# A change to a kernel

A Trainium2 kernel in raw Bass. Each change is traced through the code before it is run; then its result is given, and at the end why.

## The inputs

From the reference program:

~~~python
kernel_name = 'mk_vit_tower_cls_d2_tok_img1024_r4_51289d'
~~~

The reference program's inputs, by name, type and shape:

~~~text
x: float32 [4, 1, 512, 256]
cls_tok: float32 [1, 1, 256]
L0_tok_w_qkv: float32 [768, 256]
L0_tok_b_qkv: float32 [768]
L0_tok_w_out: float32 [256, 256]
L0_tok_b_out: float32 [256]
L0_attn_wq_w: float32 [256, 256]
L0_attn_wq_b: float32 [256]
L0_attn_wk_w: float32 [256, 256]
L0_attn_wk_b: float32 [256]
L0_attn_wv_w: float32 [256, 256]
L0_attn_wv_b: float32 [256]
L0_attn_wo_w: float32 [256, 256]
L0_attn_wo_b: float32 [256]
L0_ffn_moe_router: float32 [256, 8]
L0_ffn_moe_w13: float32 [8, 256, 1024]
L0_ffn_moe_w2: float32 [8, 512, 256]
L1_attn_Wq: float32 [256, 256]
L1_attn_bq: float32 [256]
L1_attn_Wk: float32 [256, 256]
L1_attn_bk: float32 [256]
L1_attn_Wv: float32 [256, 256]
L1_attn_bv: float32 [256]
L1_attn_Wo: float32 [256, 256]
L1_attn_bo: float32 [256]
L1_ffn_gate_wi: float32 [256, 1024]
L1_ffn_gate_bi: float32 [1024]
L1_ffn_gate_wo: float32 [1024, 256]
L1_ffn_gate_bo: float32 [256]
L1_ffn_exp_wi: float32 [8, 256, 1024]
L1_ffn_exp_bi: float32 [8, 1024]
L1_ffn_exp_wo: float32 [8, 1024, 256]
L1_ffn_exp_bo: float32 [8, 256]
~~~

## The kernel

This version passes the check below. Parts that the changes do not touch are left out, as marked.

~~~python
from contextlib import ExitStack, contextmanager
import numpy as np
import concourse.bass as bass
from concourse import mybir
F32 = mybir.dt.float32
BF16 = mybir.dt.bfloat16
U32 = mybir.dt.uint32
I32 = mybir.dt.int32
ALU = mybir.AluOpType
ACT = mybir.ActivationFunctionType
AX_X = mybir.AxisListType.X
P = 128
B = 4
S = 512
D = 256
DC = D // P
NH = 16
HD = D // NH
NQ = S // P
NT = B * NQ
G = 4
HG = NH // G
STRIP = 32
SPLIT = 3
Q_RUNS = ((0, 3, 1), (1, 2, 1), (2, 1, 1))
K_RUNS = ((2, 1, 3), (1, 1, 2), (0, 1, 1))
PARTS = 6
NLOADS = len(Q_RUNS) + len(K_RUNS)
E = 8
EPS = 1e-5
MASKED = -1e30
TAKEN = -3e38
K_TOP = 32
TILES = (2 * (NT * P + B) - E) // P + E
UNROLL = 4
SURE_TILES = 2 * (NT * P + B) // P // UNROLL * UNROLL
NOWHERE = 1 << 16
MOE_HIDDEN = 512
HIDDEN = 1024
SELU_ALPHA = 1.6732632423543772
SELU_SCALE = 1.0507009873554805
QSCALE = 1.0 / float(np.sqrt(HD))
# ... lines 43 to 48 stand in the diff
        self.nc, self.stack = nc, stack
        self.stage_sems = []
        self.fetched = self.sem(stack, "fetched")
        self.fetches = 0
    @contextmanager
    def stage(self):
        with ExitStack() as st:
            yield st
        sems, self.stage_sems = self.stage_sems, []
        self.nc.clear_and_free_semaphores(sems)
        self.nc.all_engine_barrier()
    def fetch(self, eng, pairs):
        for dst, src in pairs:
            eng.dma_start(dst, src).then_inc(self.fetched, 16)
        self.fetches += len(pairs)
    def sbuf(self, stack, name, shape, dt):
        return stack.enter_context(self.nc.sbuf_tensor(name, shape, dt))
    def psum(self, stack, name, shape, dt=F32):
        return stack.enter_context(self.nc.psum_tensor(name, shape, dt))
    def sem(self, stack, name):
        sem = self.nc.alloc_semaphore(name)
        if stack is not self.stack:
            self.stage_sems.append(sem)
        return sem
def constants(c):
    nc = c.nc
    c.ident = c.sbuf(c.stack, "ident", [P, P], F32)
    c.ident_bf = c.sbuf(c.stack, "ident_bf", [P, P], BF16)
    c.mask_qk = c.sbuf(c.stack, "mask_qk", [P, P], BF16)
    c.mask_kq = c.sbuf(c.stack, "mask_kq", [P, P], BF16)
    c.pick_cls = c.sbuf(c.stack, "pick_cls", [B, B, P], F32)
    c.before = c.sbuf(c.stack, "before", [P, P], BF16)
    c.ones_bf = c.sbuf(c.stack, "ones_bf", [P, P], BF16)
    c.iota_e = c.sbuf(c.stack, "iota_e", [P, E], F32)
    c.iota_t = c.sbuf(c.stack, "iota_t", [P, TILES], F32)
    c.steps = c.sbuf(c.stack, "steps", [P, NT + 1], F32)
    c.valid = c.sbuf(c.stack, "valid", [P, NT + 1], F32)
    c.zeros = zeros = c.sbuf(c.stack, "zeros", [P, 1, D], F32)
    c.xs_clear = c.sem(c.stack, "xs_clear")
    with c.stage() as st:
        filled = c.sem(st, "const_filled")
        with nc.Block() as block:
            @block.gpsimd
            def _(pool):
                pool.memset(c.ident[:, :], 0.0).then_inc(filled, 1)
                pool.memset(c.ident_bf[:, :], 0.0).then_inc(filled, 1)
                pool.memset(c.mask_qk[:, :], 0.0).then_inc(filled, 1)
                pool.memset(c.mask_kq[:, :], 0.0).then_inc(filled, 1)
                pool.memset(c.pick_cls[:, :, :], 0.0).then_inc(filled, 1)
                pool.wait_ge(filled, 5)
                for ident in (c.ident, c.ident_bf):
                    pool.affine_select(out=ident[:, :], in_=ident[:, :], compare_op=ALU.not_equal, fill=1.0,
                                       base=0, pattern=[[-1, P]], channel_multiplier=1).then_inc(filled, 1)
                pool.affine_select(out=c.mask_qk[:, :], in_=c.mask_qk[:, :], compare_op=ALU.is_ge, fill=MASKED,
                                   base=0, pattern=[[-1, P]], channel_multiplier=1).then_inc(filled, 1)
                pool.affine_select(out=c.mask_kq[:, :], in_=c.mask_kq[:, :], compare_op=ALU.is_ge, fill=MASKED,
                                   base=0, pattern=[[1, P]], channel_multiplier=-1).then_inc(filled, 1)
                pool.affine_select(out=c.pick_cls[:, :, :], in_=c.pick_cls[:, :, :], compare_op=ALU.not_equal,
                                   fill=1.0, base=0, pattern=[[-1, B], [0, P]],
                                   channel_multiplier=1).then_inc(filled, 1)
                pool.wait_ge(filled, 10)
                pool.memset(zeros[:, :, :], 0.0).then_inc(filled, 1)
                pool.memset(c.before[:, :], 1.0).then_inc(filled, 1)
                pool.memset(c.ones_bf[:, :], 1.0).then_inc(filled, 1)
                pool.memset(c.valid[:, :], 1.0).then_inc(filled, 1)
                pool.iota(c.iota_e[:, :], pattern=[[1, E]], base=0, channel_multiplier=0,
                          allow_small_or_imprecise_dtypes=True).then_inc(filled, 1)
                pool.iota(c.iota_t[:, :], pattern=[[1, TILES]], base=0, channel_multiplier=0,
                          allow_small_or_imprecise_dtypes=True).then_inc(filled, 1)
                pool.iota(c.steps[:, :], pattern=[[P, NT + 1]], base=0, channel_multiplier=0,
                          allow_small_or_imprecise_dtypes=True).then_inc(filled, 1)
                pool.wait_ge(filled, 17)
                pool.affine_select(out=c.before[:, :], in_=c.before[:, :], compare_op=ALU.is_gt, fill=0.0,
                                   base=0, pattern=[[1, P]], channel_multiplier=-1).then_inc(filled, 1)
                pool.affine_select(out=c.valid[:, NT:NT + 1], in_=c.valid[:, NT:NT + 1], compare_op=ALU.is_ge,
                                   fill=0.0, base=B - 1, pattern=[[0, 1]], channel_multiplier=-1).then_inc(filled, 1)
                pool.wait_ge(filled, 19)
# ... lines 126 to 131 stand in the diff
        self.loaded = [c.sem(c.stack, f"{tag}_loaded{i}") for i in range(G)]
        self.v_loaded = [c.sem(c.stack, f"{tag}_v_loaded{i}") for i in range(G)]
def load_parts(sp, dst, parts, runs, loaded):
    at = 0
    for part, n, times in runs:
        rows = slice(at * HD, (at + n * times) * HD)
        src = parts[part:part + n].rearrange("i d h t -> (i d) h t")
        if times > 1:
            src = parts[part:part + 1].broadcast_to([times, HD, HG, dst.shape[2]])
        sp.dma_start(dst[rows, :, :], src).then_inc(loaded, 16)
        at += n * times
def load_queries(sp, c, b, g, q, loaded):
    load_parts(sp, q, c.qd[b, g], Q_RUNS, loaded)
def load_keys(sp, c, b, g, k, loaded):
    load_parts(sp, k, c.kd[k.shape[2]][b, g], K_RUNS, loaded)
# ... lines 147 to 164 stand in the diff
            plain = c.sbuf(st, f"{tag}_plain", [P, 2, S], F32)
        ps = c.psum(st, f"{tag}_ps", [P, 2, S])
        ps_rot = c.psum(st, f"{tag}_ps_rot", [P, 2, S])
        ps_v = c.psum(st, f"{tag}_ps_v", [P, 2, S])
        ps_c = c.psum(st, f"{tag}_ps_c", [P, 2, S])
        cls_mm = c.sem(st, f"{tag}_cls_mm")
        cls_done = c.sem(st, f"{tag}_cls_done")
        tables = c.sem(st, f"{tag}_tables")
        qk_mm = c.sem(st, f"{tag}_qk_mm")
        full_ok = c.sem(st, f"{tag}_full_ok")
        turn_ok = c.sem(st, f"{tag}_turn_ok")
        hi_ok = c.sem(st, f"{tag}_hi_ok")
# ... lines 177 to 188 stand in the diff
            return slice(0 if cls and k // 2 == 1 else 1, S + 1)
        @block.sync
        def _(sp):
            for i in range(4):
                sp.sem_inc(stored[i], 16)
            for b in range(B):
                for k in range(4):
                    which, gg = k // 2, k % 2
                    dst = (c.qd, c.kd[S + 1 if cls else S])[which]
                    sp.wait_ge(hi_ok, b * 4 + (k + 1))
                    sp.wait_ge(mid_ok, b * 4 + (k + 1))
                    sp.wait_ge(lo_ok, 2 + b * 4 + (k + 1))
                    for i in range(2):
                        sp.dma_start(dst[b, 2 * gg + i].rearrange("i d h t -> (d h) i t"),
                                     parts[i * HD * HG:(i + 1) * HD * HG, :, k, span(k)]).then_inc(stored[k], 16)
                    if (b, k) in ((2, 0), (2, 3)):
                        g = k // 3
                        sp.wait_ge(stored[0], 16 + step_stores)
                        load_queries(sp, c, 0, g, heads.qs[g], heads.loaded[g])
                    elif (b, k) in ((2, 1), (3, 0)):
# ... lines 209 to 224 stand in the diff
            if cls:
                for gg in range(DC):
                    for ch in range(DC):
                        pe.matmul(ps_c[:, 0, gg * B:gg * B + B], w[:, ch, D + gg * P:D + gg * P + P],
                                  c.xt[:, ch, :, 0], start=ch == 0, stop=ch == DC - 1)
                for ch in range(DC):
                    mm = pe.matmul(ps_c[0:B, 1, 0:D], c.xt[:, ch, :, 0], w[:, ch, 2 * D:3 * D],
                                   start=ch == 0, stop=ch == DC - 1)
                mm.then_inc(cls_mm, 1)
            for b in range(B):
                for k in range(4):
                    which, gg = k // 2, k % 2
                    pe.wait_ge(full_ok, b * 4 + (k + 1))
                    for ch in range(DC):
                        mm = pe.matmul(ps[:, k % 2, :], w[:, ch, which * D + gg * P:which * D + gg * P + P],
                                       c.xt[:, ch, b, 1:S + 1], start=ch == 0, stop=ch == DC - 1)
                    if rope:
                        at = (3 + which) * D + gg * P
                        for ch in range(DC):
                            mm = pe.matmul(ps_rot[:, k % 2, :], w[:, ch, at:at + P],
                                           c.xt[:, ch, b, 1:S + 1], start=ch == 0, stop=ch == DC - 1)
                    mm.then_inc(qk_mm, 1)
                    pe.wait_ge(v_ok, b * NQ + (k + 1))
                    for ch in range(DC):
                        mm = pe.matmul(ps_v[:, k % 2, 0:D], c.xt[:, ch, b, 1 + k * P:1 + k * P + P],
                                       w[:, ch, 2 * D:3 * D], start=ch == 0, stop=ch == DC - 1)
                    mm.then_inc(v_mm, 1)
        @block.vector
        def _(dve):
            dve.sem_inc(full_ok, 2)
            dve.sem_inc(rest_ok, 2)
            dve.sem_inc(lo_ok, 2)
            dve.sem_inc(v_ok, 2)
            dve.wait_ge(c.fetched, fetched)
            if cls:
                dve.wait_ge(cls_mm, 1)
                for gg in range(DC):
                    dve.tensor_scalar(kcls[:, gg, :], ps_c[:, 0, gg * B:gg * B + B], qkb[:, gg, 1:2], None,
# ... lines 263 to 270 left out
            def split(b, k):
# ... lines 272 to 280 left out
                dve.tensor_tensor(va[:, bass.ds(b, 1), :, k, :, 0:HD].rearrange("p a g h d -> p (a g) h d"),
                                  ps_v[:, k % 2, 0:D].rearrange("p (g h d) -> p g h d", g=G, d=HD),
                                  vb[:, :].rearrange("p (g h d) -> p g h d", g=G, d=HD), ALU.add).then_inc(v_ok, 1)
            def image(b, before):
                done = 0
                for k in range(4):
# ... lines 287 to 310 left out
                        split(b, k - 1)
                    elif before:
                        split(b - 1, 3)
            image(0, False)
            with dve.Fori(1, B) as b:
                image(b, True)
            split(B - 1, 3)
        @block.scalar
        def _(act):
            def second_part(b, k):
                act.wait_ge(rest_ok, b * 4 + (k + 3))
                act.activation(mid[:, k, span(k)], rest[:, k % 2, span(k)], ACT.Copy).then_inc(mid_ok, 1)
            def image(b, before):
                for k in range(4):
                    act.wait_ge(full_ok, b * 4 + (k + 3))
                    act.wait_ge(stored[k], b * step_stores + 16)
                    act.activation(hi[:, k, span(k)], full[:, k % 2, span(k)], ACT.Copy).then_inc(hi_ok, 1)
                    if k:
                        second_part(b, k - 1)
                    elif before:
                        second_part(b - 1, 3)
            image(0, False)
            with act.Fori(1, B) as b:
                image(b, True)
            second_part(B - 1, 3)
        @block.gpsimd
        def _(pool):
            wide = va[:, :, :, :, :, :].rearrange("p b g n h s -> p (b g n h) s")
            pool.memset(wide, 0.0).then_inc(v_ones, 1)
            pool.wait_ge(v_ones, 1)
            pool.memset(wide[:, :, HD:HD + 1], 1.0).then_inc(v_ones, 1)
            with pool.Fori(0, B) as b:
                for k in range(4):
                    pool.wait_ge(mid_ok, b * 4 + (k + 1))
                    pool.tensor_tensor(lo[:, k, span(k)], rest[:, k % 2, span(k)], mid[:, k, span(k)],
                                       ALU.subtract).then_inc(lo_ok, 1)
def attend(c, tag, causal, heads, clear=False, fetch=()):
    nc = c.nc
    k0 = 1 if causal else 0
# ... lines 350 to 356 stand in the diff
        top = c.sbuf(st, f"{tag}_top", [P, units], F32)
        cls_raw = c.sbuf(st, f"{tag}_cls_raw", [P, units], F32)
        neg = c.sbuf(st, f"{tag}_neg", [P, units, STRIP], BF16)
        neg_sum = c.sbuf(st, f"{tag}_neg_sum", [P, units], F32)
        cls_score = c.sbuf(st, f"{tag}_cls_score", [P, units], F32)
        p_cls = c.sbuf(st, f"{tag}_p_cls", [P, 2, units], F32)
        v_cls = c.sbuf(st, f"{tag}_v_cls", [P, B, D], F32)
        cls_part = c.sbuf(st, f"{tag}_cls_part", [P, NQ, HG, HD], F32)
        raw = c.sbuf(st, f"{tag}_raw", [P, NQ, HG, HD], F32)
        den = c.sbuf(st, f"{tag}_den", [P, units], F32)
        rden = c.sbuf(st, f"{tag}_rden", [P, units], F32)
        ps_st = c.psum(st, f"{tag}_ps_st", [P, HG, S])
        ps_s = c.psum(st, f"{tag}_ps_s", [P, 2, S])
        ps_pv = c.psum(st, f"{tag}_ps_pv", [P, S])
        ps_cls = c.psum(st, f"{tag}_ps_cls", [P, S])
        neg_t = ps_cls[:, :].bitcast(BF16)[:, S:]
        ctx_t = ps_pv[:, :].rearrange("p (n h s) -> p n h s", h=HG, s=STRIP)
        loaded, v_loaded = heads.loaded, heads.v_loaded
        ready = c.sem(st, f"{tag}_ready")
        neg_clear = c.sem(st, f"{tag}_neg_clear")
        vcls_mm = c.sem(st, f"{tag}_vcls_mm")
        cls_row = c.sem(st, f"{tag}_cls_row")
        s_mm = c.sem(st, f"{tag}_s_mm")
        max_ok = c.sem(st, f"{tag}_max_ok")
        neg_chain = c.sem(st, f"{tag}_neg_chain")
        fin_chain = c.sem(st, f"{tag}_fin_chain")
        vcls_ok = c.sem(st, f"{tag}_vcls_ok")
        neg_ok = c.sem(st, f"{tag}_neg_ok")
        cls_mm = c.sem(st, f"{tag}_cls_score_mm")
        sc_ok = c.sem(st, f"{tag}_sc_ok")
        nt_mm = c.sem(st, f"{tag}_nt_mm")
        nt_out = c.sem(st, f"{tag}_nt_out")
        pcls_ok = c.sem(st, f"{tag}_pcls_ok")
        st_mm = c.sem(st, f"{tag}_st_mm")
        exp_ok = c.sem(st, f"{tag}_exp_ok")
        pv_mm = c.sem(st, f"{tag}_pv_mm")
        pv_out = c.sem(st, f"{tag}_pv_out")
        bt_mm = c.sem(st, f"{tag}_bt_mm")
        fin_ok = c.sem(st, f"{tag}_fin_ok")
        block = st.enter_context(nc.Block())
        def keys(qt):
            return (qt + 1) * P if causal else S
        def q_from(kt):
            return kt * P if causal else 0
        def over_steps(eng, step):
            step(0, 0, False, True, True)
            with eng.Fori(0, B - 1) as b:
                for g in range(1, G + 1):
                    step(b, g, True, True, True)
            for g in range(1, G):
                step(B - 1, g, True, g + 1 < G, g + 2 < G)
        @block.sync
        def _(sp):
            for s in range(B * G):
                b, g = s // G, s % G
# ... lines 412 to 419 stand in the diff
                                     c.zeros[:, :, :].broadcast_to([P, TILES, D])).then_inc(c.xs_clear, 16)
            c.fetch(sp, fetch)
        @block.gpsimd
# ... lines 423 to 428 stand in the diff
                q, k = qs[g % G], ks[g % G]
                for u in units_now:
                    qt, h = u // HG, u % HG
                    if u == 0:
                        pe.wait_ge(loaded[g % G], b * (16 * NLOADS) + 16 * NLOADS * (g // G + 1))
                    pe.wait_ge(max_ok, b * (G * units) + (g * units + u + 1))
                    lhs = q[0:PARTS * HD, h, qt * P:qt * P + P]
                    mm = pe.matmul(ps_s[:, u % 2, 0:keys(qt)], lhs, k[0:PARTS * HD, h, k0:k0 + keys(qt)],
                                   start=True, stop=not causal)
                    if causal:
                        mm = pe.matmul(ps_s[:, u % 2, qt * P:qt * P + P], c.ident_bf[:, :], c.mask_qk[:, :],
                                       start=False, stop=True)
                    mm.then_inc(s_mm, 1)
            def score_cls(b, g):
                q, k = qs[g % G], ks[g % G]
                pe.wait_ge(loaded[g % G], b * (16 * NLOADS) + 16 * NLOADS * (g // G + 1))
                for u in range(units):
                    qt, h = u // HG, u % HG
                    mm = pe.matmul(ps_cls[:, u:u + 1], q[0:PARTS * HD, h, qt * P:qt * P + P],
                                   k[0:PARTS * HD, h, 0:1], start=True, stop=True)
                mm.then_inc(cls_mm, 1)
            def turn_neg(b, g):
                pe.wait_ge(neg_ok, b * G + (g + 2))
                if not (isinstance(b, int) and b == 0 and g == 0):
                    pe.wait_ge(nt_out, b * (G * HG) + g * HG)
                for qt in range(NQ):
                    mm = pe.transpose(neg_t[:, qt * P:qt * P + P],
                                      neg[:, qt * HG:qt * HG + HG, :].rearrange("p h s -> p (h s)"), c.ident_bf[:, :])
                mm.then_inc(nt_mm, 1)
            def second(b, g, kt, pr):
                q, k = qs[g % G], ks[g % G]
                if kt == 0 and pr == 0:
                    pe.wait_ge(nt_out, b * (G * HG) + (g + 1) * HG)
                pe.wait_ge(exp_ok, b * (G * 8) + (g * 8 + 2 * kt + pr + 1))
                for h in (2 * pr, 2 * pr + 1):
                    mm = pe.matmul(ps_st[:, h, q_from(kt):], k[:, h, k0 + kt * P:k0 + kt * P + P],
                                   q[:, h, q_from(kt):], start=True, stop=not causal)
                    if causal:
                        mm = pe.matmul(ps_st[:, h, kt * P:kt * P + P], c.ident_bf[:, :], c.mask_kq[:, :],
                                       start=False, stop=True)
                mm.then_inc(st_mm, 1)
# ... lines 470 to 476 stand in the diff
                                   vs[g % G][:, kt, h * STRIP:h * STRIP + STRIP],
                                   et[:, kt % 2, h, q_from(kt):], start=kt == 0, stop=kt == NQ - 1)
                mm.then_inc(pv_mm, 1)
            def turn_back(b, g):
                pe.wait_ge(pv_out, b * G + (g + 1))
                for qt in range(NQ):
                    mm = pe.transpose(ps_pv[:, qt * P:qt * P + P], pv_rows[:, qt * P:qt * P + P], c.ident[:, :])
                mm.then_inc(bt_mm, 1)
            def step(b, g, before, more, more2):
                ahead = [EARLY]
                def scores(n):
                    if more:
                        score_units(b, g + 1, range(ahead[0], ahead[0] + n))
                    ahead[0] += n
                scores(plan[0][0])
                second(b, g, 0, 0)
                if causal and more:
                    score_cls(b, g + 1)
                scores(plan[0][1])
                second(b, g, 0, 1)
                scores(plan[0][2])
                if before:
                    turn_back(b, g - 1)
                for kt, (n0, n1, n2, n3) in enumerate(plan[1:]):
                    scores(n0)
                    second(b, g, kt + 1, 0)
                    scores(n1)
                    second(b, g, kt + 1, 1)
                    scores(n2)
                    values(b, g, kt)
                    scores(n3)
                values(b, g, NQ - 1)
                if more2:
                    score_units(b, g + 2, range(EARLY - 1))
                if more:
                    turn_neg(b, g + 1)
                if more2:
                    score_units(b, g + 2, range(EARLY - 1, EARLY))
# ... lines 515 to 523 left out
            pe.wait_ge(ready, G)
# ... lines 525 to 529 left out
        def _(act):
# ... lines 531 to 535 left out
            def neg_copy(b, g):
                act.wait_ge(nt_mm, b * G + (g + 1))
                for h in range(HG // 2):
                    act.activation(qs[g % G][PARTS * HD:P, h, :], neg_t[h * STRIP:h * STRIP + STRIP, :], ACT.Copy
                                   ).then_inc(nt_out, 1)
            def step(b, g, before, more, more2):
                for kt in range(NQ):
                    act.wait_ge(pv_mm, b * (G * NQ) + (g * NQ + kt + 1))
# ... lines 544 to 547 left out
                act.wait_ge(pv_mm, b * (G * NQ) + (g * NQ + NQ + 2))
# ... lines 549 to 561 left out
        def _(dve):
# ... lines 563 to 592 left out
            def neg_copy(b, g):
                dve.wait_ge(nt_mm, b * G + (g + 1))
                for h in range(HG // 2, HG):
                    dve.tensor_copy(qs[g % G][PARTS * HD:P, h, :], neg_t[h * STRIP:h * STRIP + STRIP, :]
# ... lines 597 to 643 left out
            dve.sem_inc(pv_mm, 2)
# ... lines 645 to 659 left out
def load_by_position(sp, c, b, g, v, loaded):
    sp.dma_start(v[:, 0:NQ, :], c.vp[b, g, 0:S, :].rearrange("(n p) w -> p n w", p=P)).then_inc(loaded, 16)
    sp.dma_start(v[0:1, NQ:, :], c.vp[b, g:g + 1, S:S + 1, :]).then_inc(loaded, 16)
def attend_top(c, tag, heads, w_in, w_out, gate, idx, weight, out):
    nc = c.nc
    QS = STRIP
# ... lines 666 to 669 left out
    WIDE = S + 1
# ... lines 671 to 681 left out
    with c.stage() as st:
        qs, ks, vs = heads.qs, heads.ks, heads.vs
# ... lines 684 to 697 left out
        parts = c.sbuf(st, f"{tag}_next_parts", [P, 2, SPLIT, WIDE], BF16)
        lo, mid, hi = parts[:, :, 0], parts[:, :, 1], parts[:, :, 2]
        va = c.sbuf(st, f"{tag}_next_va", [P, 2, NH, STRIP], F32)
# ... lines 701 to 728 left out
        loaded, v_loaded = heads.loaded, heads.v_loaded
# ... lines 730 to 741 left out
        pv_mm = c.sem(st, f"{tag}_pv_mm")
# ... lines 743 to 761 left out
        ready = c.sem(st, "gate_ready")
# ... lines 763 to 787 left out
        stored = [c.sem(st, f"{tag}_next_stored{i}") for i in range(2)]
        v_ones = c.sem(st, f"{tag}_next_v_ones")
        v_mm = c.sem(st, f"{tag}_next_v_mm")
        v_ok = c.sem(st, f"{tag}_next_v_ok")
        v_out = c.sem(st, f"{tag}_next_v_out")
# ... lines 793 to 802 left out
        before, last = [], {}
# ... lines 804 to 826 left out
        begins, at = [], 0.0
# ... lines 828 to 872 left out
        def bank_free(eng, name, T):
            if bank_before[name, T] is not None:
                part, t = bank_before[name, T]
                sem, count = {"context_out": (ct_out, t + 1), "sum_copy": (sum_out, t + 1),
# ... lines 877 to 881 left out
                              "values_out0": (v_ok, 2 * t - 1), "values_out1": (v_ok, 2 * t)}[part]
# ... lines 883 to 929 left out
        def _(sp):
            for b in range(B):
                if b:
                    for k in range(4):
# ... lines 934 to 936 left out
                        if k % 2:
                            sp.wait_ge(v_ok, 2 * (b - 1) + k // 2 + 1)
                            for t in range(2):
                                at = 1 + (k // 2 * 2 + t) * P
                                sp.dma_start(c.vp[b, :, at:at + P, :].rearrange("g p w -> p g w"),
                                             va[:, t, :, :].rearrange("p (g h) s -> p g (h s)", g=G)).then_inc(v_out, 16)
                        sp.wait_ge(mid_ok, n + 1)
                        sp.wait_ge(lo_ok, n + 1)
                        for i in range(2):
                            sp.dma_start(dst[b, 2 * (k % 2) + i].rearrange("i d h t -> (d h) i t"),
                                         parts[i * HD * HG:(i + 1) * HD * HG, n % 2, :, span(k)]).then_inc(stored[n % 2], 16)
                    for i in range(2):
                        sp.wait_ge(stored[i], 16 * 2 * 2 * b)
                    sp.wait_ge(v_out, 16 * NQ * b)
                for g in range(G + 1):
                    if g < G:
                        if b:
                            sp.wait_ge(s_mm, PER_TILE * (NQ * b - 1) + 4 * g + 4)
                        if b or g >= heads.ahead:
                            load_step(sp, c, b, g, qs[g], ks[g], loaded[g])
                    if g:
                        if b:
                            sp.wait_ge(pv_mm, G * (NQ * b - 1) + g)
                        load_by_position(sp, c, b, g - 1, vs[g - 1], v_loaded[g - 1])
# ... lines 961 to 967 left out
        def _(pe):
            def scores(U):
                b, J, g, j = place(U)
                q, k = qs[g], ks[g]
                own = keys(U) - QS
                base = bank(U)
                if j == 0:
                    pe.wait_ge(loaded[g], 16 * NLOADS * (b + 1))
# ... lines 976 to 1004 left out
            def values(m):
                b, J, g, _ = place(4 * m)
                v = vs[g]
                if J == 0:
                    pe.wait_ge(v_loaded[g], 16 * 2 * (b + 1))
# ... lines 1010 to 1020 left out
                mm.then_inc(pv_mm, 1)
# ... lines 1022 to 1139 left out
        def _(act):
# ... lines 1141 to 1148 left out
            def turned(U):
                J, m = place(U)[1], U // 4
                act.wait_ge(t_mm, U + 1)
                if m >= 2:
                    act.wait_ge(pv_mm, m - 1)
# ... lines 1154 to 1158 left out
            def values_out(m):
                act.wait_ge(pv_mm, m + 1)
# ... lines 1161 to 1163 left out
            def returned(m):
# ... lines 1165 to 1168 left out
                act.activation(raw_ctx[:, n % 2, g * HG:g * HG + HG, :],
                               ps_back.rearrange("p (h s) -> p h s", s=STRIP)[:, :, 0:HD + 1], ACT.Copy
# ... lines 1171 to 1177 left out
            def first_part(b, k):
# ... lines 1179 to 1189 left out
                if n >= 2:
                    act.wait_ge(stored[n % 2], 16 * 2 * (n // 2))
# ... lines 1192 to 1196 left out
            def value_tiles_out(b, i):
# ... lines 1198 to 1201 left out
                if n:
                    act.wait_ge(v_out, 16 * 2 * n)
                act.activation(va[:, :, :, 0:HD].rearrange("p t h d -> p (t h) d"),
                               ps_x[:, :].rearrange("p (a d) -> p a d", d=HD), ACT.Copy).then_inc(v_ok, 1)
# ... lines 1206 to 1225 left out
            def hidden_out(T, half):
                r = rows(T)
                src = hid_bank(T, half)
                if T == 0 and half == 0:
                    act.wait_ge(ready, READY)
# ... lines 1231 to 1292 left out
        def _(pool):
# ... lines 1294 to 1323 left out
            def root(T):
# ... lines 1325 to 1328 left out
                if T == 0:
                    pool.wait_ge(ready, READY)
                pool.tensor_tensor(rstd[0:r, n:n + 1], spread[0:r, n:n + 1], minus_half[0:r, :], ALU.pow
                                   ).then_inc(rstd_ok, 1)
            def follow(k, half):
# ... lines 1334 to 1342 left out
                if (T := due("add_bias", k, half)) is not None and T < LAST:
                    if T == 0:
                        pool.wait_ge(ready, READY)
# ... lines 1346 to 1375 left out
        def _(dve):
# ... lines 1377 to 1432 left out
            dve.memset(va[:, :, :, HD:HD + 1].rearrange("p t h s -> p (t h) s"), 1.0).then_inc(v_ones, 1)
            dve.memset(va[:, :, :, HD + 1:].rearrange("p t h s -> p (t h) s"), 0.0).then_inc(v_ones, 1)
            dve.memset(ones[:, :], 1.0).then_inc(v_ones, 1)
            dve.memset(shift[:, :], float(np.log(SELU_ALPHA))).then_inc(ready, 1)
            dve.memset(logits[:, :], 1.0).then_inc(ready, 1)
            dve.memset(minus_half[:, :], -0.5).then_inc(ready, 1)
# ... lines 1439 to 1627 left out
        both = c.sbuf(st, f"{tag}_both", [P, n_all, E], BF16)
# ... lines 1629 to 1635 left out
        at = c.sbuf(st, f"{tag}_at", [P, 2, n_all], F32)
# ... lines 1637 to 1714 left out
def run_gated_experts(c, tag, w1, w2, hidden):
    nc = c.nc
    HC = hidden // P
    with c.stage() as st:
# ... lines 1719 to 1743 left out
        def _(sp):
# ... lines 1745 to 1757 left out
            for i in range(2, TILES + lag):
                if i < SURE_TILES + 2:
                    reload_rows(i)
                elif i < TILES:
# ... lines 1762 to 1766 left out
                elif j >= 0:
# ... lines 1768 to 1900 left out
def last_experts(c, tag, xn, idx, weight, w_in_dram, b_in_dram, w_out_dram, b_out_dram, out):
# ... lines 1902 to 1905 left out
    with c.stage() as st:
        both = c.sbuf(st, f"{tag}_both", [P, n_all, E], BF16)
# ... lines 1908 to 1964 left out
        at = pre[:, 0, 0:2 * n_all].rearrange("p (k n) -> p k n", k=2)
# ... lines 1966 to 1969 left out
        def parts(it, k, part, more):
# ... lines 1971 to 2016 left out
        def _(pe):
# ... lines 2018 to 2023 left out
            def first(it, k):
                e = pe.value_load(c.owner[0:1, bass.ds(it * 2 + k, 1)], min_val=0, max_val=E - 1)
                pe.wait_ge(x_out, it * 2 + (k + 2))
                for part in range(2):
                    pe.wait_ge(hid_ok, parts(it, k, part, 1))
# ... lines 2029 to 2033 left out
            def turn_hidden(it, k):
                for part in range(2):
                    pe.wait_ge(hid_ok, parts(it, k, part, 3))
                    pe.wait_ge(pre_ok, parts(it, k, part, 1))
# ... lines 2038 to 2041 left out
            def second(it, k):
                e = pe.value_load(c.owner[0:1, bass.ds(it * 2 + k, 1)], min_val=0, max_val=E - 1)
                pe.wait_ge(y_ok, it * 2 + (k + 1))
                for part in range(2):
                    pe.wait_ge(selu_ok, parts(it, k, part, 3))
# ... lines 2047 to 2079 left out
        def _(act):
# ... lines 2081 to 2086 left out
            def hidden_copy(it, k):
                for part in range(2):
                    act.wait_ge(h_mm, parts(it, k, part, 1))
                    act.wait_ge(ht_mm, parts(it, k, part, 1))
                    act.activation(hid[:, part, :], ps_h[:, part, :], ACT.Copy).then_inc(hid_ok, 1)
            def grow(it, k):
                for part in range(2):
                    act.wait_ge(low_ok, parts(it, k, part, 3))
                    act.wait_ge(selu_ok, parts(it, k, part, 1))
# ... lines 2096 to 2120 left out
        def _(pool):
            hits = found(pool)
            with pool.If(hits > 0):
# ... lines 2124 to 2132 left out
                with pool.Fori(0, TILES // 2) as it:
                    for k in range(2):
                        with pool.If(used > it * 2 + k):
                            for part in range(2):
                                pool.wait_ge(pre_ok, parts(it, k, part, 3))
                                pool.wait_ge(grown_ok, parts(it, k, part, 1))
# ... lines 2139 to 2152 left out
        def _(dve):
            S_P = S // P
            def before_second(it, k):
                e = dve.value_load(c.owner[0:1, bass.ds(it * 2 + k, 1)], min_val=0, max_val=E - 1)
                for part in range(2):
                    dve.wait_ge(ht_mm, parts(it, k, part, 3))
                    dve.wait_ge(low_ok, parts(it, k, part, 1))
                    dve.wait_ge(high_ok, parts(it, k, part, 1))
# ... lines 2161 to 2165 left out
                for part in range(2):
                    dve.wait_ge(pre_ok, parts(it, k, part, 3))
                    dve.wait_ge(selu_ok, parts(it, k, part, 1))
                    dve.tensor_scalar(high[:, part, :], pre[:, part, :], 0.0, -SELU_ALPHA, ALU.max, ALU.add
                                      ).then_inc(high_ok, 1)
                for part in range(2):
                    dve.wait_ge(grown_ok, parts(it, k, part, 3))
                    dve.wait_ge(high_ok, parts(it, k, part, 3))
# ... lines 2174 to 2329 left out
def gather_project(c, tag, came, w, qkb, vb, weight, fetch, ahead, heads):
# ... lines 2331 to 2333 left out
    with c.stage() as st:
# ... lines 2335 to 2342 left out
        parts = c.sbuf(st, f"{tag}_parts", [P, SPLIT, 4, S + 1], BF16)
        lo, mid, hi = parts[:, 0], parts[:, 1], parts[:, 2]
        xt = c.sbuf(st, f"{tag}_xt", [P, DC, S], F32)
        xc = c.sbuf(st, f"{tag}_xc", [P, DC, B], F32)
        va = c.sbuf(st, f"{tag}_va", [P, G, NQ, HG, STRIP], F32)
        vc = c.sbuf(st, f"{tag}_vc", [B, NH, STRIP], F32)
# ... lines 2349 to 2372 left out
        stored = c.sem(st, f"{tag}_stored")
        qb_ok = c.sem(st, f"{tag}_qb_ok")
        v_mm = c.sem(st, f"{tag}_v_mm")
        v_ok = c.sem(st, f"{tag}_v_ok")
        v_ones = c.sem(st, f"{tag}_v_ones")
        vc_ok = c.sem(st, f"{tag}_vc_ok")
        v_out = c.sem(st, f"{tag}_v_out")
# ... lines 2380 to 2387 left out
        def _(sp):
            c.fetch(sp, fetch)
            for dst, src in ahead:
                sp.dma_start(dst, src).then_inc(c.upper_in, 16)
            for k in range(QUARTERS):
# ... lines 2393 to 2397 left out
                for i in range(2):
                    sp.dma_start(dst[0, 2 * gg + i].rearrange("i d h t -> (d h) i t"),
                                 parts[i * HD * HG:(i + 1) * HD * HG, :, k, span(k)]).then_inc(stored, 16)
            sp.wait_ge(v_ok, NQ)
            for g in range(G):
                sp.dma_start(c.vp[0, g, 1:, :].rearrange("(n p) w -> p n w", p=P),
                             va[:, g, :, :, :].rearrange("p n h s -> p n (h s)")).then_inc(v_out, 16)
            sp.wait_ge(vc_ok, 3)
            sp.dma_start(c.vp[:, :, 0, :], vc[:, :, :].rearrange("b (g h) s -> b g (h s)", g=G)).then_inc(v_out, 16)
            sp.wait_ge(stored, 16 * 2 * QUARTERS)
            for g in range(heads.ahead):
                load_step(sp, c, 0, g, heads.qs[g], heads.ks[g], heads.loaded[g])
            sp.wait_ge(v_out, 16 * (G + 1))
# ... lines 2411 to 2427 left out
        def _(pe):
# ... lines 2429 to 2449 left out
            def quarter(k):
# ... lines 2451 to 2459 left out
                if k >= 2:
                    pe.wait_ge(v_ok, k - 1)
# ... lines 2462 to 2509 left out
        def _(dve):
# ... lines 2511 to 2552 left out
            def split(k):
# ... lines 2554 to 2556 left out
                dve.tensor_tensor(va[:, :, k, :, 0:HD], ps_v[:, k % 2, 0:D].rearrange(
                    "p (g h d) -> p g h d", g=G, d=HD), vb[:, :].rearrange("p (g h d) -> p g h d", g=G, d=HD),
                    ALU.add).then_inc(v_ok, 1)
# ... lines 2560 to 2570 left out
            for q, k in zip(heads.qs, heads.ks):
                dve.tensor_copy(q[PARTS * HD:P, :, :].rearrange("p h (a t) -> p (h a) t", t=STRIP),
                                c.ident_bf[PARTS * HD:P, PARTS * HD:P].rearrange("p (a t) -> p a t", a=1).broadcast_to(
                                    [STRIP, HG * S // STRIP, STRIP])).then_inc(masks_ok, 1)
                for h in range(HG):
                    dve.tensor_copy(k[PARTS * HD:P, h, 1:].rearrange("p (a t) -> p a t", t=STRIP),
                                    c.mask_qk[PARTS * HD:P, PARTS * HD:P].rearrange("p (a t) -> p a t", a=1
                                                                                    ).broadcast_to([STRIP, S // STRIP, STRIP])
                                    ).then_inc(masks_ok, 1)
            wide = va[:, :, :, :, :].rearrange("p g n h s -> p (g n h) s")
# ... lines 2581 to 2587 left out
                normalise(i - 1)
            class_tokens()
            normalise(NQ)
            for k in range(QUARTERS):
                add(NQ + 1 + k)
                quarter(k)
                normalise(NQ + 1 + k)
                if k >= 2:
                    third_part(k - 2)
                if k:
                    split(k - 1)
            add(2 * NQ + 1)
            split(QUARTERS - 1)
            third_part(QUARTERS - 2)
            normalise(2 * NQ + 1)
            third_part(QUARTERS - 1)
            for i in range(2 * NQ + 2, COUNT):
                add(i)
                if i > 2 * NQ + 2:
                    normalise(i - 1)
            normalise(COUNT - 1)
def projection_buffers(c, stack, a, tag):
    w, qkb = a[f"{tag}_w"], a[f"{tag}_qkb"]
    buffers = (c.sbuf(stack, f"{tag}_w", list(w.shape), F32), c.sbuf(stack, f"{tag}_qkb", list(qkb.shape), F32),
               c.sbuf(stack, f"{tag}_vb", [P, D], F32))
    return buffers, [(buffers[0][:, :, :], w), (buffers[1][:, :, :], qkb),
                     (buffers[2][:, :], a[f"{tag}_vb"].partition_broadcast(P))]
def upper_weights(c, stack, a):
    wo = c.sbuf(stack, "top_wo", [P, DC, D], F32)
    bo = c.sbuf(stack, "top_bo", [P, D], F32)
    wi, gbi = c.sbuf(stack, "gate_wi", [P, DC, HIDDEN], F32), c.sbuf(stack, "gate_bi", [P, HIDDEN // P], F32)
    gwo, gbo = c.sbuf(stack, "gate_wo", [P, HIDDEN // P, D], F32), c.sbuf(stack, "gate_bo", [P, D], F32)
    c.upper_in = c.sem(c.stack, "upper_in")
    return (wo, bo), (wi, gbi, gwo, gbo), [
        (gbi[:, :], a["gate_bi"]), (wo[:, :, :], a["top_wo"]), (bo[:, :], a["top_bo"].partition_broadcast(P)),
        (wi[:, :, :], a["gate_wi"]), (gwo[:, :, :], a["gate_wo"]), (gbo[:, :], a["gate_bo"].partition_broadcast(P))]
def program(nc, a, out):
    with ExitStack() as stack:
        c = Chip(nc, stack)
# ... lines 2627 to 2633 stand in the diff
        constants(c)
        c.h = c.sbuf(stack, "h", [P, NT + 1, D], F32)
        c.vcls = c.sbuf(stack, "vcls", [B, D], F32)
        c.row = c.sbuf(stack, "row", [P, 2, NT + 1], U32)
        c.owner = c.sbuf(stack, "owner", [P, TILES], I32)
        c.used = c.sbuf(stack, "used", [P, 1], I32)
        c.hits = c.sbuf(stack, "hits", [P, 1], I32)
        idx = c.sbuf(stack, "idx", [P, NT + 1, 2], F32)
        weight = c.sbuf(stack, "weight", [P, 2, NT + 1], F32)
        c.ctx = c.sbuf(stack, "ctx", [P, NT + 1, D], F32)
        with ExitStack() as wide:
            c.xt = c.sbuf(wide, "xt", [P, DC, B, S + 1], F32)
            w_tok, get_tok = projection_buffers(c, wide, a, "tok")
            w_rot, get_rot = projection_buffers(c, wide, a, "rot")
            tables = [c.sbuf(wide, f"rot_{name}", [P, 2, S], F32) for name in ("cos", "sin")]
            get_rot += [(t[:, h, :], a[name]) for t, name in zip(tables, ("cos", "sin")) for h in range(2)]
            load_patches(c, a["x_t"], a["cls"], get_tok)
            with ExitStack() as near:
                heads = Heads(c, near, "tok", S, 2)
                project(c, "tok", *w_tok, cls=False, heads=heads)
                attend(c, "tok", causal=False, heads=heads, clear=True, fetch=get_rot)
            attend_out(c, "tok", a["tok_wo"], a["tok_bo"], residual=False, cls=False)
            with ExitStack() as near:
                heads = Heads(c, near, "rot", S + 1, 2)
                project(c, "rot", *w_rot, cls=True, heads=heads, rope=tables)
                attend(c, "rot", causal=True, heads=heads)
            w13 = c.sbuf(wide, "moe_w13", [P, DC, E, 2 * MOE_HIDDEN], F32)
            w2 = c.sbuf(wide, "moe_w2", [P, MOE_HIDDEN // P, E, D], F32)
            fetch = [(w13[:, ch], a["moe_w13"][:, ch]) for ch in range(DC)] + [(w2[:, :, :, :], a["moe_w2"])]
            attend_out(c, "rot", a["rot_wo"], a["rot_bo"], residual=True, cls=True, keep=c.ctx, fetch=fetch)
            route_moe(c, "moe", a["router"], idx, weight)
            dispatch(c, "moe", c.ctx, idx)
            run_gated_experts(c, "moe", w13, w2, MOE_HIDDEN)
        with ExitStack() as upper:
            w_out, gate, ahead = upper_weights(c, upper, a)
            w_top, get_top = projection_buffers(c, upper, a, "top")
            c.kcls = c.sbuf(upper, "top_kcls", [P, DC, B], F32)
            c.qb = c.sbuf(upper, "top_qb", [P, DC], F32)
            heads = Heads(c, upper, "top", S + 1, 1)
            gather_project(c, "top", "moe", *w_top, weight, get_top, ahead, heads)
            attend_top(c, "top", heads, w_top, w_out, gate, idx, weight, out)
# ... lines 2675 to 2679 left out
    return _split_rows(np.stack(vectors, axis=1))
# ... lines 2681 to 2728 left out
def kernel(**inputs):
# ... lines 2730 to 2733 left out
    aps = {k: nc.dram_tensor(f"in_{k}", list(v.shape), mybir.dt.from_np(v.dtype), kind="ExternalInput").ap()
           for k, v in arrays.items()}
    out = nc.dram_tensor("out", list(_OUT), F32, kind="ExternalOutput").ap()
# ... lines 2737 to 2739 left out
~~~

## The check

Each version is built for the chip and then run in the instruction-level simulator with its race detector on. The run must end, and the outputs must be finite and agree with the reference within bounds. A version can fail by a data race, a semaphore race, a deadlock, NaN or inf, wrong values, a read of memory that it has not written, or a refusal by the build. The simulator fills memory that was never written with NaN and refuses most reads of bytes that still belong to an earlier tile. The race detector takes semaphore waits and drains, with what follows from them, as order. Queue order serves between TensorE's matmuls and transposes, except in the row-tile case below; on another engine it does not order a compute instruction's write after an earlier compute instruction's read, whatever the distance. It also counts as data races, when nothing orders them, two engines on one PSUM bank and 32-partition quadrant, reads included; two matmuls from different row tiles of one tiling mode into one bank and quadrant; and two Pool instructions in which different Q7 cores both read or both write the same 16 partitions, the cores being counted from each operand's start partition. A wait on an engine's compute instruction covers its earlier compute instructions. Most reads of SBUF or PSUM bytes last written under another tensor's name are refused, padding included.

## Change 1, to the kernel above

~~~diff
--- before.py
+++ after.py
@@ -43,6 +43,7 @@
 FIRST_PASS = {False: ((1, 1, 1), (1, 1, 1, 0), (1, 1, 1, 0), (1, 1, 1, 1)),
               True: ((1, 2, 1), (1, 2, 1, 1), (1, 1, 1, 0), (1, 0, 0, 0))}
 EARLY = 3
+STEP_STORES = 16 * 2
 FINISH_AFTER = 4
 class Chip:
     def __init__(self, nc, stack):
@@ -126,6 +127,10 @@
 class Heads:
     def __init__(self, c, stack, tag, width, ahead):
         self.ahead = ahead
+        if ahead > 1:
+            self.parts = c.sbuf(stack, f"{tag}_parts", [P, SPLIT, 4, S + 1], BF16)
+            self.va = c.sbuf(stack, f"{tag}_va", [P, B, G, NQ, HG, STRIP], F32)
+            self.stored = [c.sem(c.stack, f"{tag}_stored{i}") for i in range(4)]
         self.qs = [c.sbuf(stack, f"{tag}_qs{i}", [P, HG, S], BF16) for i in range(G)]
         self.ks = [c.sbuf(stack, f"{tag}_ks{i}", [P, HG, width], BF16) for i in range(G)]
         self.vs = [c.sbuf(stack, f"{tag}_vs{i}", [P, NQ + (1 if ahead == 1 else 0), P], F32) for i in range(G)]
@@ -147,18 +152,16 @@
 def load_step(sp, c, b, g, q, k, loaded):
     load_queries(sp, c, b, g, q, loaded)
     load_keys(sp, c, b, g, k, loaded)
-def load_values(sp, c, b, g, v, loaded):
-    sp.dma_start(v[:, :, :].rearrange("p n w -> p (n w)"), c.vd[b, :, g, :]).then_inc(loaded, 16)
 def project(c, tag, w, qkb, vb, cls, heads, rope=None):
     nc = c.nc
     turns = 2 if rope else 0
     with c.stage() as st:
         full = c.sbuf(st, f"{tag}_full", [P, 2, S + 1], F32)
         rest = c.sbuf(st, f"{tag}_rest", [P, 2, S + 1], F32)
-        parts = c.sbuf(st, f"{tag}_parts", [P, SPLIT, 4, S + 1], BF16)
+        parts = heads.parts
         lo, mid, hi = parts[:, 0], parts[:, 1], parts[:, 2]
         kcls = c.sbuf(st, f"{tag}_kcls", [P, DC, B], F32)
-        va = c.sbuf(st, f"{tag}_va", [P, B, G, NQ, HG, STRIP], F32)
+        va = heads.va
         if rope:
             cos, sin = rope
             turned = c.sbuf(st, f"{tag}_turned", [P, 2, S], F32)
@@ -177,12 +180,11 @@
         rest_ok = c.sem(st, f"{tag}_rest_ok")
         mid_ok = c.sem(st, f"{tag}_mid_ok")
         lo_ok = c.sem(st, f"{tag}_lo_ok")
-        stored = [c.sem(st, f"{tag}_stored{i}") for i in range(4)]
+        stored = heads.stored
         v_mm = c.sem(st, f"{tag}_v_mm")
         v_ok = c.sem(st, f"{tag}_v_ok")
         v_ones = c.sem(st, f"{tag}_v_ones")
-        v_out = c.sem(st, f"{tag}_v_out")
-        step_stores = 16 * 2
+        step_stores = STEP_STORES
         fetched = 16 * c.fetches
         block = st.enter_context(nc.Block())
         def span(k):
@@ -209,16 +211,6 @@
                         g = b - 2
                         sp.wait_ge(stored[2], 16 + step_stores)
                         load_keys(sp, c, 0, g, heads.ks[g], heads.loaded[g])
-                    elif (b, k) in ((2, 2), (3, 1)):
-                        g = b - 2
-                        sp.wait_ge(v_out, 16 * 2)
-                        load_values(sp, c, 0, g, heads.vs[g], heads.v_loaded[g])
-                sp.wait_ge(v_ok, 2 + (b + 1) * NQ)
-                sp.dma_start(c.vd[b], va[:, b, :, :, :, :].rearrange("p g n h s -> p g (n h s)")
-                             ).then_inc(v_out, 16)
-            sp.wait_ge(v_out, 16 * B)
-            for i in range(4):
-                sp.wait_ge(stored[i], 16 + B * step_stores)
         @block.tensor
         def _(pe):
             pe.wait_ge(c.fetched, fetched)
@@ -350,7 +342,7 @@
     units = NQ * HG
     plan = FIRST_PASS[causal]
     with c.stage() as st:
-        qs, ks, vs = heads.qs, heads.ks, heads.vs
+        qs, ks, vs, va = heads.qs, heads.ks, heads.vs, heads.va
         et = c.sbuf(st, f"{tag}_et", [P, 2, HG, S], F32)
         pv_rows = c.sbuf(st, f"{tag}_pv_rows", [P, S], F32)
         rowmax = c.sbuf(st, f"{tag}_rowmax", [P, 2, units], F32)
@@ -412,8 +404,10 @@
                 if s >= G:
                     sp.wait_ge(pv_mm, 2 + NQ * (s - G + 1))
                 if s >= heads.ahead:
-                    load_step(sp, c, b, g, qs[g], ks[g], loaded[g])
-                    load_values(sp, c, b, g, vs[g], v_loaded[g])
+                    sp.wait_ge(heads.stored[g // 2], 16 + STEP_STORES * (b + 1))
+                    load_queries(sp, c, b, g, qs[g], loaded[g])
+                    sp.wait_ge(heads.stored[2 + g // 2], 16 + STEP_STORES * (b + 1))
+                    load_keys(sp, c, b, g, ks[g], loaded[g])
                 if clear and s == G:
                     for xs in c.xs.values():
                         sp.dma_start(xs.rearrange("(p r) d -> p (r d)", p=P).rearrange("p (n w) -> p n w", w=D),
@@ -423,6 +417,13 @@
         def _(pool):
             for i in range(G):
                 pool.memset(ks[i][PARTS * HD:P, :, :], 1.0).then_inc(ready, 1)
+            pool.wait_ge(ready, G)
+            for s in range(B * G):
+                b, g = s // G, s % G
+                if s >= G:
+                    pool.wait_ge(pv_mm, 2 + NQ * (s - G + 1))
+                pool.tensor_copy(vs[g][:, :, :], va[:, b, g, :, :, :].rearrange("p n h s -> p n (h s)")
+                                 ).then_inc(v_loaded[g], 1)
         @block.tensor
         def _(pe):
             def score_units(b, g, units_now):
@@ -470,7 +471,7 @@
             def values(b, g, kt):
                 pe.wait_ge(exp_ok, b * (G * 8) + (g * 8 + 2 * kt + 4))
                 if kt == 0:
-                    pe.wait_ge(v_loaded[g % G], b * 16 + 16 * (g // G + 1))
+                    pe.wait_ge(v_loaded[g % G], b + (g // G + 1))
                     pe.wait_ge(fin_ok, b * G + (g + 1))
                 for h in range(HG):
                     mm = pe.matmul(ps_pv[h * STRIP:h * STRIP + STRIP, q_from(kt):],
@@ -2627,7 +2628,6 @@
         c.qd = nc.dram_tensor("q_parts", [B, G, SPLIT, HD, HG, S], BF16, kind="Internal").ap()
         c.kd = {w: nc.dram_tensor(f"k{w}_parts", [B, G, SPLIT, HD, HG, w], BF16, kind="Internal").ap()
                 for w in (S, S + 1)}
-        c.vd = nc.dram_tensor("v_rows", [B, P, G, NQ * P], F32, kind="Internal").ap()
         c.vp = nc.dram_tensor("v_by_position", [B, G, S + 1, P], F32, kind="Internal").ap()
         c.xs = {t: nc.dram_tensor(f"{t}_xs", [TILES * P, D], F32, kind="Internal").ap() for t in ("moe", "last")}
         c.ys = {t: nc.dram_tensor(f"{t}_ys", [TILES * P, D], F32, kind="Internal").ap() for t in ("moe", "last")}
~~~

### Trace

1. Hunks in order.
 - `STEP_STORES = 16 * 2` replaces the local constant.
 - `Heads` with `ahead > 1` gains `parts`, `va` and four `stored` semaphores on `c.stack`.
 - `load_values` goes.
 - `project` takes `parts`, `va` and `stored` from `heads`; `v_out` goes.
 - `project`'s SP stream loses the early value loads, the wait on `v_ok`, the store to `c.vd`, and the final waits on `v_out` and `stored`.
 - `attend` takes `va`. SP waits on `heads.stored` before the query and key loads.
 - Pool copies `va` into `vs[g]` and adds 1 to `v_loaded[g]`. PE's wait becomes `b + (g // G + 1)`.
 - `c.vd` goes.

2. Values of `stored[k]`. SP adds 16 first, then each image adds two DMAs of 16, so after image b the value is 16 + 32(b+1): 48, 80, 112, 144. Index k is `which * 2 + gg`, and its store writes groups `2 * gg + i`. Queries of group g therefore belong to `stored[g // 2]` and keys to `stored[2 + g // 2]`, which is what `attend` waits on. At s=2 (b=0, g=2) the waits are `stored[1] >= 48` and `stored[3] >= 48`; at s=9 (b=2, g=1), `stored[0]` and `stored[2] >= 112`; at s=15, `stored[1]` and `stored[3] >= 144`. The amounts are reachable.

3. Can a later image's DMA fill a count early? The Trainium skill warns that two DMAs in flight on one semaphore can pass a threshold before the first has landed. Image b's ACT copy waits `stored[k] >= b * step_stores + 16` before `hi_ok`, and SP issues that image's stores only after `hi_ok`. So all of image b-1's increments for k have arrived before image b's DMAs exist. The threshold is also the full sum of both DMAs of the image. No foreign increment can meet it.

4. Stores left in flight at the end of `project`. Image 3's DMAs may still read `parts` when the stage closes. `parts` belongs to `near`, which outlives both stages, and nothing printed in `attend` writes it. The stage clears only `stage_sems`; `c.sem(c.stack, ...)` keeps `stored` out of that list. Before `near` closes, SP waits for 144 on `stored[0]` and `stored[2]` (s=12, 13) and on `stored[1]` and `stored[3]` (s=14, 15). All eight final stores are covered before the memory can be reused.

5. Early loads still in `project`: (2,0) and (2,3) load queries 0 and 1 after `stored[0] >= 48`; (2,1) and (3,0) load keys 0 and 1 after `stored[2] >= 48`. That is image 0, groups 0 and 1. `attend` skips s=0 and s=1 through `s >= heads.ahead`, ahead being 2. No load is lost or repeated.

6. What went with the removed waits? SP waited on `v_ok` up to 18 (2 + 16). PE now waits on it up to 3*4+4 = 16, so no printed wait covers the last two DVE increments. Is Pool's later read of `va` ordered after `split(B - 1, 3)`, and is the clear of `v_ok` ordered after its last increment? Between them stand the end of `nc.Block()`, the clear and `self.nc.all_engine_barrier()`. The barrier orders the `va` read if it drains DVE, and drains count as order. The clear comes before that barrier and leans on the exit of the Block, whose body is not printed. DVE is a compute queue, unlike a DMA, so draining it finishes the increment. This stays a residual doubt, not a shown failure.

7. Who writes `va`? Pool sets `wide` to 0.0, then column HD to 1.0, and DVE writes 0:HD for each b and k. Every element is written under the name that `attend` reads. The copy takes `va[:, b, g, :, :, :]`, [P, 4, 4, 32] seen as [P, 4, 128], into `vs[g]`, which with ahead 2 is [P, 4, 128] F32. The layout `p g n h s` that went through `c.vd` gave the same rows. Both sides are SBUF and start at partition 0, so Pool may run it.

8. Reuse of `vs[g]`. Pool waits `pv_mm >= 2 + NQ * (s - G + 1)`: 6 at s=4, 10 at s=5, 50 at s=15. DVE adds 2 and each step adds 4, so 6 means step 0's four value passes are complete, and 50 means step 11's are. PE's last read of the old `vs[g]` precedes the write.

9. `v_loaded[g]`. Pool gives one per image. `values(0, 0, 0)` waits for 1. In the loop, b=1, g=2 waits for 2; g=4 refers to group 0 of image b+1 and waits b+2, so b=2 gives 4. The last, (3, 3), waits for 4. The semaphores are separate per tag and start at 0. The top tag still uses DMA counts `16 * 2 * (b + 1)` with its own semaphores, so the units do not mix.

10. Pool neighbours. The `ks` memsets start at partition 96 and the copies at 0, so different Q7 cores may be counted for partitions 96 to 127. They touch different tensors, and `pool.wait_ge(ready, G)` stands between them besides. Successive copies start at 0 on both sides, so each core keeps its own partitions.

11. A cycle? Pool's copy for s needs step s-4. PE's step s needs `v_loaded` from that copy; its scores need loads that wait on `stored`, already issued in `project`. Pool at s=4 needs only step 0, whose copy was made first. SP at s=4 waits on the same `pv_mm` as before. No wait points forward.

12. Space. Added during `attend`: `parts` 3*4*513*2 = 12312 bytes and `va` 32768. Persistent tensors take about 42 KB, `wide` 43 KB, q/k/v 41 KB, `attend`'s printed buffers 26 KB; with 45 KB the sum is about 197 KB, against about 208 KiB usable. That leaves over 10 KiB. Four of the eight now-persistent semaphores belong to each tag; the growth is small.

13. The top heads have ahead 1 and so no `parts`, `va` or `stored`. `gather_project` allocates its own `parts`, `va` and `stored`, and `attend_top` its own `parts` and `va`. No printed line still uses `c.vd`.

14. Weighing: counts, layout and lifetimes agree. The riskiest new access is Pool's read of `va` in the next stage, closed by the stage's `self.nc.all_engine_barrier()`; the clear of `v_ok` is the leftover risk and would show as a semaphore race. Next comes image 3's stores crossing the stage, closed by `sp.wait_ge(heads.stored[g // 2], 16 + STEP_STORES * (b + 1))` and its key twin. The forecast is a pass.

Verdict before the run: it passes the check (chance of passing: 82 in 100).

### Result

The version passed the check. It also gave the right result on a Trainium2 chip.

## Why change 1 passed

A near version failed with a data race:

~~~text
RaceCondition: Serialization hazard (Pool instruction with Q7 core 0 writing SBUF partitions 96-111 then Pool instruction with Q7 core 6 writing SBUF partitions 96-111): the earlier instruction is Pool instruction #47 and engine Pool is only synchronized with Pool instructions through #43 when the current instruction issues; two Q7 cores both reading, or both writing, the same 16 SBUF partitions at the same time can corrupt data and hang the Pool engine (seen on trn2 hardware). Make the Pool engine wait for the earlier instruction's completion before it issues the current one.
Earlier instruction:
[cut]
~~~

From that version to this one:

~~~diff
--- before.py
+++ after.py
@@ -418,4 +418,5 @@
             for i in range(G):
                 pool.memset(ks[i][PARTS * HD:P, :, :], 1.0).then_inc(ready, 1)
+            pool.wait_ge(ready, G)
             for s in range(B * G):
                 b, g = s // G, s % G
~~~

The place nearest to breaking is the start of `attend`'s Pool stream. Four memsets write `ks[i][PARTS * HD:P, :, :]`, which starts at partition 96. The first `pool.tensor_copy(vs[g][:, :, :], ...)` starts at partition 0.

By the message, Q7 core 0 writes partitions 96-111 in the earlier instruction and core 6 writes them in the later one. This agrees with counting cores from each operand's start. The copy reads `va` and writes `vs[g]`, so it shares no tensor with the memsets. The rule, from the check and the message, concerns two cores both reading, or both writing, the same 16 partitions, whatever the tensor. The Trainium skill adds that consecutive Pool instructions are no barrier between Q7 cores.

`pool.wait_ge(ready, G)` closes it, since each memset adds 1 to `ready` and all four must finish. The near version differs only by lacking that line. There Pool was synchronized only through #43 when the copy issued. The earlier instruction, #47, is likely the last memset; the pair's names are cut off.

Later copies all start at partition 0 on both operands, so each core keeps its own partitions. In the kernel before the change, the printed Pool stream of `attend` had only the memsets, all from partition 96, with no copy behind them.

The trace in hindsight. The forecast was right. Step 10 decided it: it found starts 96 and 0, partitions 96 to 127, and `pool.wait_ge(ready, G)` between them. Its first reason, "They touch different tensors", is true of the code but closes nothing, since the near version had different tensors too and still failed. The wait, called "besides", is the whole protection, and step 14 passed it over as the riskiest place. The `stored`, `pv_mm` and `v_loaded` counts and the byte sums recount correctly. Step 6 left a doubt on the clear of `v_ok`, resting on the Block's unprinted exit; step 12's total could not include buffers in left-out lines. The pass settles both for this version in the check.

To carry over. When a Pool instruction is added after others, compare the start partitions of their operands. If different Q7 cores then both read or both write the same 16 partitions, look for a Pool wait on the earlier instruction's completion or a drain between them, even where the tensors differ.
